# Value projection of head pairs 2 and 3 computed from float32r high and low parts of the weights and the transposed context

A Trainium2 kernel in raw Bass, reviewed for correctness before it was run.

## The reference

~~~python
import numpy as np
import jax
import jax.numpy as jnp
def _softmax(x, axis=-1):
    return jax.nn.softmax(x, axis=axis)
def _gelu(x):
    return jax.nn.gelu(x, approximate=True)
def _silu(x):
    return jax.nn.silu(x)
def _sigmoid(x):
    return jax.nn.sigmoid(x)
def _layernorm(x, axis=-1, eps=1e-05):
    m = jnp.mean(x, axis=axis, keepdims=True)
    v = jnp.var(x, axis=axis, keepdims=True)
    return (x - m) / jnp.sqrt(v + eps)
def _scatter_add(tgt, idx, src, axis=0):
    return tgt.at[idx].add(src)
def _segment_sum(src, seg, n):
    return jax.ops.segment_sum(src, seg, n)
kernel_name = 'mk_flamingo_gated_d1_seqx_r4_1e13eb'
def setup_inputs(seed: int=0):
    np.random.seed(seed)
    _w = jnp.asarray
    def _rec_inputs():
        import jax
        import jax.numpy as jnp
        _rk = jax.random.key(seed)
        x = -0.0002928 + 1 * jax.random.normal(jax.random.fold_in(_rk, 1), (2, 1024, 256), jnp.float32)
        _lenS = 1024 - jax.random.randint(jax.random.fold_in(_rk, 7), (2,), 0, max(1, 1024 // 4) + 1, jnp.int32)
        _lenS2 = 77 - jax.random.randint(jax.random.fold_in(_rk, 8), (2,), 0, max(1, 77 // 4) + 1, jnp.int32)
        _ctx_1024P = jax.random.normal(jax.random.fold_in(_rk, 11), (2, 16, 256), jnp.float32)
        _ctx_1024c = jax.random.dirichlet(jax.random.fold_in(_rk, 511), 0.3 * jnp.ones((16,), jnp.float32), (2, 77))
        _ctx_1024t = jnp.einsum('bsk,bkd->bsd', _ctx_1024c, _ctx_1024P)
        _ctx_1024t = _ctx_1024t * jax.lax.rsqrt(jnp.mean(jnp.square(_ctx_1024t)) + 1e-12) * 0.953939
        ctx_1024 = -1.52775e-05 + 0.999936 * (_ctx_1024t + 0.3 * jax.random.normal(jax.random.fold_in(_rk, 611), (2, 77, 256), jnp.float32))
        _g = jax.random.normal(jax.random.fold_in(_rk, 9001), (2, 1), jnp.float32)
        _g = jnp.sign(_g) * jnp.maximum(jnp.abs(_g), 1.0) + (_g == 0) * 1.0
        g_xattn = _g[0]
        g_ffn = _g[1]
        return (x, ctx_1024, g_xattn, g_ffn)
    x, ctx_1024, g_xattn, g_ffn = _rec_inputs()
    def _L0_xattn_setup():
        import jax, jax.numpy as jnp
        import numpy as np
        DIM = 256
        NUM_HEADS = 8
        HEAD_DIM = 64
        INNER = NUM_HEADS * HEAD_DIM
        key = jax.random.key(seed)
        ks = jax.random.split(key, 7)
        B, N, M = (8, 128, 1024)
        x = jax.random.normal(ks[0], (B, N, DIM), dtype=jnp.float32)
        context = jax.random.normal(ks[1], (B, M, DIM), dtype=jnp.float32)
        s_in = 1.0 / np.sqrt(DIM)
        s_inner = 1.0 / np.sqrt(INNER)
        Wq = jax.random.normal(ks[2], (DIM, INNER), dtype=jnp.float32) * s_in
        Wk = jax.random.normal(ks[3], (DIM, INNER), dtype=jnp.float32) * s_in
        Wv = jax.random.normal(ks[4], (DIM, INNER), dtype=jnp.float32) * s_in
        Wo = jax.random.normal(ks[5], (INNER, DIM), dtype=jnp.float32) * s_inner
        bo = jax.random.normal(ks[6], (DIM,), dtype=jnp.float32) * 0.01
        return {'x': x, 'context': context, 'Wq': Wq, 'Wk': Wk, 'Wv': Wv, 'Wo': Wo, 'bo': bo}
    _L0_xattn_all = _L0_xattn_setup()
    _L0_xattn_in = {k: v for k, v in _L0_xattn_all.items() if k in ('Wq', 'Wk', 'Wv', 'Wo', 'bo')}
    del _L0_xattn_all
    def _L0_ffn_setup():
        import jax, jax.numpy as jnp
        import numpy as np
        def fixed_quant(x, width, frac_width):
            scale = jnp.float32(2.0 ** frac_width)
            imax = jnp.float32(2 ** (width - 1) - 1)
            imin = jnp.float32(-2 ** (width - 1))
            return jnp.clip(jnp.round(x * scale), imin, imax) / scale
        IN_F, HID_F, OUT_F = (256, 1024, 256)
        B, S = (4, 512)
        ACT_Q = (8, 4)
        W_Q = (8, 6)
        BIAS_Q = (8, 6)
        def quantized_linear(x, w, b):
            xq = fixed_quant(x, *ACT_Q)
            wq = fixed_quant(w, *W_Q)
            bq = fixed_quant(b, *BIAS_Q)
            return jnp.einsum('bsi,oi->bso', xq, wq) + bq
        def quantized_relu(x):
            return jax.nn.relu(fixed_quant(x, *ACT_Q))
        key = jax.random.key(seed)
        k_x, k_w1, k_b1, k_w2, k_b2 = jax.random.split(key, 5)
        x = jax.random.normal(k_x, (B, S, IN_F), dtype=jnp.float32)
        w1 = jax.random.normal(k_w1, (HID_F, IN_F), dtype=jnp.float32) / np.sqrt(IN_F)
        b1 = jax.random.normal(k_b1, (HID_F,), dtype=jnp.float32) / np.sqrt(IN_F)
        w2 = jax.random.normal(k_w2, (OUT_F, HID_F), dtype=jnp.float32) / np.sqrt(HID_F)
        b2 = jax.random.normal(k_b2, (OUT_F,), dtype=jnp.float32) / np.sqrt(HID_F)
        return {'x': x, 'w1': w1, 'b1': b1, 'w2': w2, 'b2': b2}
    _L0_ffn_all = _L0_ffn_setup()
    _L0_ffn_in = {k: v for k, v in _L0_ffn_all.items() if k in ('w1', 'b1', 'w2', 'b2')}
    del _L0_ffn_all
    return {'x': x, 'ctx_1024': ctx_1024, 'g_xattn': g_xattn, 'g_ffn': g_ffn, 'L0_xattn_Wq': _L0_xattn_in['Wq'], 'L0_xattn_Wk': _L0_xattn_in['Wk'], 'L0_xattn_Wv': _L0_xattn_in['Wv'], 'L0_xattn_Wo': _L0_xattn_in['Wo'], 'L0_xattn_bo': _L0_xattn_in['bo'], 'L0_ffn_w1': _L0_ffn_in['w1'], 'L0_ffn_b1': _L0_ffn_in['b1'], 'L0_ffn_w2': _L0_ffn_in['w2'], 'L0_ffn_b2': _L0_ffn_in['b2']}
def reference(x, ctx_1024, g_xattn, g_ffn, L0_xattn_Wq, L0_xattn_Wk, L0_xattn_Wv, L0_xattn_Wo, L0_xattn_bo, L0_ffn_w1, L0_ffn_b1, L0_ffn_w2, L0_ffn_b2):
    import jax
    import jax.numpy as jnp
    def _L0_xattn_ref(x, context, Wq, Wk, Wv, Wo, bo):
        import jax, jax.numpy as jnp
        import numpy as np
        DIM = 256
        NUM_HEADS = 8
        HEAD_DIM = 64
        INNER = NUM_HEADS * HEAD_DIM
        B, N, _ = x.shape
        M = context.shape[1]
        scale = HEAD_DIM ** (-0.5)
        q = (x @ Wq).reshape(B, N, NUM_HEADS, HEAD_DIM).transpose(0, 2, 1, 3)
        k = (context @ Wk).reshape(B, M, NUM_HEADS, HEAD_DIM).transpose(0, 2, 1, 3)
        v = (context @ Wv).reshape(B, M, NUM_HEADS, HEAD_DIM).transpose(0, 2, 1, 3)
        attn = jax.nn.softmax(jnp.einsum('bhnd,bhmd->bhnm', q, k) * scale, axis=-1)
        out = jnp.einsum('bhnm,bhmd->bhnd', attn, v)
        out = out.transpose(0, 2, 1, 3).reshape(B, N, INNER)
        return out @ Wo + bo
    def _L0_ffn_ref(x, w1, b1, w2, b2):
        import jax, jax.numpy as jnp
        import numpy as np
        def fixed_quant(x, width, frac_width):
            scale = jnp.float32(2.0 ** frac_width)
            imax = jnp.float32(2 ** (width - 1) - 1)
            imin = jnp.float32(-2 ** (width - 1))
            return jnp.clip(jnp.round(x * scale), imin, imax) / scale
        IN_F, HID_F, OUT_F = (256, 1024, 256)
        B, S = (4, 512)
        ACT_Q = (8, 4)
        W_Q = (8, 6)
        BIAS_Q = (8, 6)
        def quantized_linear(x, w, b):
            xq = fixed_quant(x, *ACT_Q)
            wq = fixed_quant(w, *W_Q)
            bq = fixed_quant(b, *BIAS_Q)
            return jnp.einsum('bsi,oi->bso', xq, wq) + bq
        def quantized_relu(x):
            return jax.nn.relu(fixed_quant(x, *ACT_Q))
        h = quantized_linear(x, w1, b1)
        h = quantized_relu(h)
        out = quantized_linear(h, w2, b2)
        return out
    x = x + jnp.tanh(g_xattn[0]) * _L0_xattn_ref(_layernorm(x, axis=-1), ctx_1024, L0_xattn_Wq, L0_xattn_Wk, L0_xattn_Wv, L0_xattn_Wo, L0_xattn_bo)
    x = x + jnp.tanh(g_ffn[0]) * _L0_ffn_ref(_layernorm(x, axis=-1), L0_ffn_w1, L0_ffn_b1, L0_ffn_w2, L0_ffn_b2)
    return x
_drawn_inputs = setup_inputs
def setup_inputs(seed=0):
    import zlib
    import numpy as np
    out = dict(_drawn_inputs(seed))
    spreads = {}
    factors = {'L0_xattn_bo': 4.159}
    for name, (base, spread) in spreads.items():
        noise = np.random.default_rng([zlib.crc32(name.encode()), seed]).standard_normal(out[name].shape)
        drawn = base * np.exp(spread * noise) if base else spread * noise
        out[name] = jnp.asarray(drawn.astype(out[name].dtype))
    for name, factor in factors.items():
        out[name] = (out[name] * factor).astype(out[name].dtype)
    return out
~~~

## The kernel before

This version passed the check below.

Parts that the change does not touch are left out, as marked.

~~~python
from contextlib import ExitStack
import concourse.bass as bass
from concourse import mybir
ALU = mybir.AluOpType
ACT = mybir.ActivationFunctionType
AX = mybir.AxisListType
F32 = mybir.dt.float32
BF16 = mybir.dt.bfloat16
F32R = mybir.dt.float32r
I8 = mybir.dt.int8
P = 128
B, N, D = 2, 1024, 256
M = 77
H, HD = 8, 64
INNER = H * HD
F = 1024
DK = D // P
PAIRS = H // 2
HALF = H // 2 * M
HM = H * M
MP = 2 * M
MW = 80
HMP = H * MW
MC = HMP // P
FC = F // P
TB = N // P
TILES = B * TB
TP = TILES // 2
SCALE = float(HD) ** -0.5
EPS = 1e-5
AQ, WQ = 16.0, 64.0
WARM = 7
FIRST_OF = tuple(range(0, TILES, 2))
BIAS_IN = {TILES - 5: (TILES - 9, TILES - 8), TILES - 4: (TILES - 7, TILES - 6), TILES - 3: (TILES - 5, TILES - 4),
           TILES - 2: (TILES - 3,), TILES - 1: (TILES - 2,)}
K_LAST = TILES - 4
HEAD0 = 1
WIN = 32
FLANK = WIN // 2
WINDOWS = HMP // 2 // WIN
EVEN = ((0, 0), (1, 0), (2, 0), (3, 1)), ((4, 1), (5, 2), (2, 1), (7, 2)), ((8, 3), (9, 3), (6, 2), (7, 3))
ODD = ((2, 0), (3, 1), (0, 0), (1, 0)), ((2, 1), (7, 2), (4, 1), (5, 2)), ((6, 2), (7, 3), (8, 3), (9, 3))
assert HEAD0 + M <= MW and HMP % P == 0 and 2 * MW == 5 * WIN and P == 4 * WIN
PARTS = ((0, 0), (0, 1), (1, 0))
LOW_FROM_PSUM = (3,)
LOW_FIRST = ((0, 0), (1, 0), (0, 1))
def flamingo_kernel(nc, x, ctx_in, g_xattn, g_ffn, wq, wk, wv, wo, bo, w1, b1, w2, b2, out):
    x_v = x.rearrange("b (j p t) d -> p b j t d", p=P, t=2)
    out_v = out.rearrange("b (j p t) d -> p b j t d", p=P, t=2)
    with ExitStack() as stack:
        def sb(name, shape, dt=F32):
            return stack.enter_context(nc.sbuf_tensor(name, shape, dt))
        def ps(name, shape):
            return stack.enter_context(nc.psum_tensor(name, shape, F32))
        def sem(name):
            return stack.enter_context(nc.semaphore(name))
        def words_of(name, shape):
            with nc.sbuf_tensor(name + "_words", shape, F32R) as words:
# ... lines 59 to 61 left out
        ctx_sb = sb("ctx_sb", [M, B, D])
        wq_words, wq_sb = words_of("wq_sb", [P, DK, INNER])
        wk_sb = sb("wk_sb", [P, DK, INNER])
        wv_sb = sb("wv_sb", [P, DK, INNER])
        wo_sb = sb("wo_sb", [P, PAIRS, D])
        w1_sb = sb("w1_sb", [P, FC, D])
        w2_sb = sb("w2_sb", [P, DK, F])
        bo_sb = sb("bo_sb", [1, D])
        bo_parts = sb("bo_parts", [1, 2, D], F32R)
        g_sb = sb("g_sb", [P, 2])
        b1_sb = sb("b1_sb", [P, FC])
        b2_sb = sb("b2_sb", [P, D])
        ident = sb("ident", [P, P])
        ident_r = sb("ident_r", [P, P], F32R)
        ident_b = sb("ident_b", [P, P], BF16)
        minus_ident = sb("minus_ident", [P, P], F32R)
        mhalf = sb("mhalf", [P, 4])
        ctxT = sb("ctxT", [P, DK, MP])
        wqT = sb("wqT", [P, PAIRS, D])
        kT = sb("kT", [P, PAIRS, MP])
        vz = sb("vz", [P, B, PAIRS, FLANK + MW + FLANK])
        a_sb = sb("a_sb", [P, 2, B, DK, HM], F32R)
        u_sb = sb("u_sb", [P, 2, B * MC, D], F32R)
        a1_whole = sb("a1_whole", [P, DK, HM])
        u_whole = sb("u_whole", [P, 2, 2 * D])
        w1q = sb("w1q", [P, FC, D], I8)
        w2q = sb("w2q", [P, DK, F], I8)
        w1T = sb("w1T", [P, DK, F], BF16)
        w2T = sb("w2T", [P, FC, D], BF16)
        b1q = sb("b1q", [P, FC], I8)
        b1z = sb("b1z", [P, FC])
        b2q = sb("b2q", [P, D], I8)
        b2_gated = sb("b2_gated", [P, D])
        tg = sb("tg", [P, 2])
        st1 = sb("st1", [P, TILES, 6])
        mv1 = sb("mv1", [P, TILES, 2])
        ve1 = sb("ve1", [P, TILES])
# ... lines 99 to 130 left out
        OWN_BANK = {3: h_ps[:, 1, 0:D], 4: h_ps[:, 0, 0:D]}
# ... lines 132 to 146 left out
        a_banks = {(0, 0): of_ps, (1, 0): sc_ps, (0, 1): tr_banks, (1, 1): h_ps}
        def a_psum_of(c, half, b):
            return a_banks[c, half][:, :, 0:2 * MP].rearrange("p q (j b m) -> p q j b m", j=2, b=B)[:, :, :, b, :]
        def a_part(a, half):
            return a.rearrange("p (q j m) -> p q j m", q=2, m=M)[:, :, 2 * half:2 * half + 2, :]
        a_units = ((0, 0), (1, 0), (0, 1), (1, 1))
        def u_of(b, n, part):
            first, end = ((0, 2), (3, 5), (2, 3))[n]
            return u_sb[:, part, MC * b + first:MC * b + end, :].rearrange("p c n -> p (c n)")
        u_banks = {(0, 0): h_ps[:, 0, :], (0, 1): h_ps[:, 1, :], (0, 2): ffn_ps,
                   (1, 0): h_ps[:, 0, :], (1, 1): h_ps[:, 1, :], (1, 2): ffn_ps}
        x_in = [sem(f"x_in{j}") for j in range(5)]
        ctx_in_sb = sem("ctx_in_sb")
        wk_in = [sem(f"wk_in{c}") for c in range(DK)]
        wq_in, wv_in, wo_in, w1_in, w2_in = (sem(n) for n in (
            "wq_in", "wv_in", "wo_in", "w1_in", "w2_in"))
        g_in, bo_in, b1_in, b2_in = sem("g_in"), sem("bo_in"), sem("b1_in"), sem("b2_in")
        zeroed, ident_set, consts, vz_zero, pad_set = (sem(n) for n in (
            "zeroed", "ident_set", "consts", "vz_zero", "pad_set"))
        ctxT_psum, ctxT_ready = sem("ctxT_psum"), sem("ctxT_ready")
        k_psum, k01_ready, k23_ready = sem("k_psum"), sem("k01_ready"), sem("k23_ready")
        wqT_psum, wqT_even, wqT_odd = sem("wqT_psum"), sem("wqT_even"), sem("wqT_odd")
        a_psum, a_high, a_ready = sem("a_psum"), sem("a_high"), sem("a_ready")
        a1_copied, a1_high, a1_low = sem("a1_copied"), sem("a1_high"), sem("a1_low")
        u_copied, u_low_pool = sem("u_copied"), sem("u_low_pool")
        v_psum, v01_ready, v23_ready = sem("v_psum"), sem("v01_ready"), sem("v23_ready")
        u_psum, u_high, u_ready = sem("u_psum"), sem("u_high"), sem("u_ready")
        u_rest, u_low_act = sem("u_rest"), sem("u_low_act")
        tg_ready, bo_high, bo_low, bo_rows = sem("tg_ready"), sem("bo_high"), sem("bo_low"), sem("bo_rows")
        w1_rounded, w2_rounded, wT_psum, w1T_ready, w2T_ready = (sem(n) for n in (
            "w1_rounded", "w2_rounded", "wT_psum", "w1T_ready", "w2T_ready"))
        b1_step, b1_ready, b2_step, b2_ready = sem("b1_step"), sem("b1_ready"), sem("b2_step"), sem("b2_ready")
        st1_done, mv1_ready, ve1_ready, rstd1_ready = (sem(n) for n in (
            "st1_done", "mv1_ready", "ve1_ready", "rstd1_ready"))
        xT_rest = sem("xT_rest")
        xn_first, xn_ready, xT_psum, xT_high, xT_ready = sem("xn_first"), sem("xn_ready"), sem("xT_psum"), sem("xT_high"), sem("xT_ready")
        scores_ready, max_ready, centered, exp_done = sem("scores_ready"), sem("max_ready"), sem("centered"), sem("exp_done")
        den_ready, rden_ready, probs_ready = sem("den_ready"), sem("rden_ready"), sem("probs_ready")
        pT_rest = sem("pT_rest")
# ... lines 186 to 196 left out
        def live(T):
            return 0 <= T < TILES
        def centred(T, bank):
            return 2 * T + bank + 1 if T < 2 else T + 3
        @block.sync
        def _(sp):
# ... lines 203 to 205 left out
            sp.dma_start(x_sb[:, 0:2, :], x_v[:, 0, 0, :, :]).then_inc(x_in[0], 16)
            sp.dma_start(wv_sb[:, :, :], wv.rearrange("(c p) n -> p c n", p=P)).then_inc(wv_in, 16)
            sp.dma_start(x_sb[:, 2:4, :], x_v[:, 0, 1, :, :]).then_inc(x_in[1], 16)
            sp.dma_start(x_sb[:, 4:6, :], x_v[:, 0, 2, :, :]).then_inc(x_in[2], 16)
# ... lines 210 to 230 left out
        def _(pool):
            nc.gpsimd.memset(ident[:, :], 0.0).then_inc(zeroed, 1)
            pool.wait_ge(zeroed, 1)
            nc.gpsimd.affine_select(out=ident[:, :], in_=ident[:, :], compare_op=ALU.not_equal, fill=1.0, base=0,
                                    pattern=[[-1, P]], channel_multiplier=1).then_inc(ident_set, 1)
            pool.wait_ge(ident_set, 1)
            nc.gpsimd.tensor_copy(ident_r[:, :], ident[:, :]).then_inc(consts, 1)
            nc.gpsimd.tensor_copy(ident_b[:, :], ident[:, :]).then_inc(consts, 1)
            nc.gpsimd.memset(mhalf[:, :], -0.5).then_inc(consts, 1)
            nc.gpsimd.tensor_scalar(minus_ident[:, :], ident[:, :], -1.0, 1.0, ALU.mult, ALU.mult).then_inc(consts, 1)
            def rstd_first(first, end):
                t = slice(first, end)
                pool.wait_ge(mv1_ready, end)
                if first == 0:
                    pool.wait_ge(consts, 3)
                nc.gpsimd.tensor_scalar(ve1[:, t], mv1[:, t, 1], EPS, 1.0, ALU.add, ALU.mult).then_inc(ve1_ready, 1)
                pool.wait_ge(ve1_ready, len([T for T in FIRST_OF if T <= first]))
                nc.gpsimd.tensor_tensor(rstd1[:, t], ve1[:, t], mhalf[:, 0:end - first], ALU.pow).then_inc(rstd1_ready, end - first)
            def softmax_scale(T):
                pool.wait_ge(rden_ready, T + 1)
                nc.gpsimd.tensor_tensor(probs_v(T), probs_v(T), rden[:, T % 2, :].unsqueeze(2).to_broadcast([P, H, M]),
                                        ALU.mult).then_inc(probs_ready, 1)
            def normalise_second(T):
                i = T % 2
                if T == TILES - 1:
                    pool.wait_ge(ve2_dve, 2)
                else:
                    pool.wait_ge(mv2_ready, T + 1)
                    variance_second(T)
                nc.gpsimd.tensor_tensor(rstd2[:, i, :], ve2[:, i, :], mhalf[:, 0:1], ALU.pow).then_inc(rstd2_ready, 1)
                if T + 2 == TILES - 1:
                    softmax_scale(T + 2)
                pool.wait_ge(rstd2_ready, T + 1)
                if T >= 2:
                    pool.wait_ge(yT_psum, T - 1)
                nc.gpsimd.tensor_scalar(yq[:, i, :], x_sb[:, T, :], nm2[:, i, 0:1], rstd2[:, i, 0:1],
                                        ALU.add, ALU.mult).then_inc(yq_ready, 1)
            def variance_second(T):
                i = T % 2
                nc.gpsimd.tensor_scalar(ve2[:, i, :], mv2[:, i, 1:2], EPS, 1.0 / (AQ * AQ), ALU.add, ALU.mult).then_inc(ve2_ready, 1)
                nc.gpsimd.tensor_scalar(nm2[:, i, :], mv2[:, i, 0:1], -1.0, 1.0, ALU.mult, ALU.mult).then_inc(ve2_ready, 1)
                pool.wait_ge(ve2_ready, 2 * T + 2)
            def a1_parts(c):
                pool.wait_ge(a1_copied, 3 + c)
                nc.gpsimd.tensor_copy(a_sb[:, 0, 1, c, :], a1_whole[:, c, :]).then_inc(a1_high, 1)
                pool.wait_ge(a1_high, c + 1)
                nc.gpsimd.tensor_tensor(a_sb[:, 1, 1, c, :], a1_whole[:, c, :], a_sb[:, 0, 1, c, :].bitcast(F32),
                                        ALU.subtract).then_inc(a1_low, 1)
            def u_low(b, n):
                pool.wait_ge(u_high, 3 * b + n + 1)
                pool.wait_ge(u_copied, 1 if b == 0 else 2 + n)
                nc.gpsimd.tensor_tensor(u_of(b, n, 1), u_whole[:, n, :], u_of(b, n, 0).bitcast(F32),
                                        ALU.subtract).then_inc(u_low_pool, 1)
            def bias_parts():
                pool.wait_ge(bo_in, 16)
                nc.gpsimd.tensor_copy(bo_parts[:, 0, :], bo_sb[:, :]).then_inc(bo_high, 1)
                pool.wait_ge(bo_high, 1)
                nc.gpsimd.tensor_tensor(bo_parts[:, 1, :], bo_sb[:, :], bo_parts[:, 0, :].bitcast(F32),
                                        ALU.subtract).then_inc(bo_low, 1)
            def bias_rows(b):
                if b == 0:
                    pool.wait_ge(bo_low, 1)
                    pool.wait_ge(u_ready, 1)
                else:
                    pool.wait_ge(u_low_pool, 2)
                nc.gpsimd.tensor_copy(u_sb[0:1, :, MC * b, :], bo_parts[:, :, :].bitcast(F32)).then_inc(bo_rows, 1)
            def hidden_widen(k, n):
                p, half = k // 2, k % 2
                pool.wait_ge(hid_rounded, 2 * k + 1 + n if k <= K_LAST else K_LAST + k + 2)
                c = 4 * half + 2 * n
                nc.gpsimd.tensor_copy(hid[:, p, c:c + 2, :, :].rearrange("p c i r -> p (c i r)"),
                                      hid_q[:, (2 * k + n) % 4, :]).then_inc(hid_ready, 1)
            def hidden_bias():
                pool.wait_ge(b1_in, 16)
                nc.gpsimd.tensor_scalar(b1q[:, :], b1_sb[:, :], WQ, 1.0, ALU.mult, ALU.mult).then_inc(b1_step, 1)
                pool.wait_ge(b1_step, 1)
                nc.gpsimd.tensor_scalar(b1z[:, :], b1q[:, :], AQ / WQ, 1.0, ALU.mult, ALU.mult).then_inc(b1_ready, 1)
            def output_bias():
                pool.wait_ge(b2_in, 16)
                nc.gpsimd.tensor_scalar(b2q[:, :], b2_sb[:, :], WQ, 1.0, ALU.mult, ALU.mult).then_inc(b2_step, 1)
                pool.wait_ge(b2_step, 1)
                pool.wait_ge(tg_ready, 1)
                nc.gpsimd.tensor_scalar(b2_gated[:, :], b2q[:, :], 1.0 / WQ, tg[:, 1:2], ALU.mult, ALU.mult).then_inc(b2_ready, 1)
            def add_bias(T):
                if T == 0:
                    pool.wait_ge(b2_ready, 1)
                pool.wait_ge(yq_ready, T + 1)
                nc.gpsimd.tensor_tensor(x_sb[:, T, :], x_sb[:, T, :], b2_gated[:, :], ALU.add).then_inc(bias_added, 1)
            rstd_first(0, 2)
            a1_parts(0)
            bias_parts()
            softmax_scale(0)
            u_low(0, 1)
            bias_rows(0)
            rstd_first(2, 4)
            hidden_bias()
            for s in range(TILES):
                if 1 <= s <= 4:
                    softmax_scale(s + 1)
                if live(s - 1):
                    normalise_second(s - 1)
                if live(s + 2) and not 1 <= s <= 4:
                    softmax_scale(s + 1)
                if s == 0:
                    a1_parts(1)
                if s % 2 == 1 and s < TILES - 4:
                    rstd_first(s + 3, s + 5)
                if s == 1:
# ... lines 339 to 354 left out
        def _(act):
            def xT_copy(T):
                act.wait_ge(xT_psum, T + 1)
                nc.scalar.copy(xT[:, T % 2, 0, :, :].rearrange("p c n -> p (c n)"), xT_of(T)).then_inc(xT_high, 1)
            def xT_low_copy(T):
                act.wait_ge(xT_rest, T - 2)
                nc.scalar.copy(xT[:, T % 2, 1, :, :].rearrange("p c n -> p (c n)"), xT_of(T)).then_inc(xT_ready, 1)
            def minus_centred(T):
                act.wait_ge(mv1_ready, T + 1)
# ... lines 364 to 370 left out
            def a_copy(n):
                c, half = a_units[n]
                act.wait_ge(a_psum, n + 1)
                nc.scalar.copy(a_part(a_sb[:, 0, 0, c, :], half), a_psum_of(c, half, 0)).then_inc(a_high, 1)
            def a1_copy(n):
                c, half = a_units[n]
                act.wait_ge(a_psum, n + 1)
                if half == 1:
                    act.wait_ge(a_ready, n + 1)
                nc.scalar.copy(a_part(a1_whole[:, c, :], half), a_psum_of(c, half, 1)).then_inc(a1_copied, 1)
            def u_copy_whole(b, n):
                act.wait_ge(u_psum, 3 * b + n + 1)
                if (b, n) == (1, 1):
                    act.wait_ge(u_low_pool, 1)
                nc.scalar.copy(u_whole[:, n, :], u_banks[b, n]).then_inc(u_copied, 1)
            def u_copy(b, n):
                act.wait_ge(u_psum, 3 * b + n + 1)
                nc.scalar.copy(u_of(b, n, 0), u_banks[b, n]).then_inc(u_high, 1)
            def u_low_copy():
                act.wait_ge(u_rest, 1)
                nc.scalar.copy(u_of(1, 2, 1), u_banks[1, 2]).then_inc(u_low_act, 1)
            def pT_copy(T):
                act.wait_ge(pT_psum, T + 1)
                nc.scalar.copy(pT[:, T % 2, 0, :], pT_ps).then_inc(pT_high, 1)
            def pT_low_copy(T):
                act.wait_ge(pT_rest, 1 + LOW_FROM_PSUM.index(T))
                nc.scalar.copy(pT[:, T % 2, 1, :], pT_ps).then_inc(pT_low, 1)
            def hidden_round(k, n):
                p, half = k // 2, k % 2
# ... lines 400 to 418 left out
                for h in halves:
                    nc.scalar.activation(dst[:, 1024 * h:1024 * h + 1024], src[:, 1024 * h:1024 * h + 1024], ACT.Copy,
                                         scale=WQ).then_inc(done, 1)
            def w1T_copy():
                act.wait_ge(wT_psum, 1)
                src = wT_ps.bitcast(I8).rearrange("p (n c) -> p c n", c=DK)
                for c in range(DK):
                    nc.scalar.activation(w1T[:, c, :], src[:, c, :], ACT.Copy, scale=1 / WQ).then_inc(w1T_ready, 1)
            def w2T_copy():
                act.wait_ge(wT_psum, 2)
                src = wT_ps.bitcast(I8).rearrange("p (q n e) -> p e q n", q=4, e=2)
                dst = w2T[:, :, :].rearrange("p (q e) n -> p e q n", e=2)
                for e in range(2):
                    nc.scalar.activation(dst[:, e, :, :], src[:, e, :, :], ACT.Copy, scale=1 / (WQ * AQ)).then_inc(w2T_ready, 1)
            act.dma_start(ctx_sb[:, 1, :], ctx_in[1, :, :]).then_inc(ctx_in_sb, 16)
            act.dma_start(wk_sb[:, 1, :], wk[P:2 * P, :]).then_inc(wk_in[1], 16)
            act.wait_ge(ctxT_psum, 1)
            nc.scalar.copy(ctxT[:, :, :].rearrange("p c n -> p (c n)"), sc_ps[:, 0, 0:DK * MP]).then_inc(ctxT_ready, 1)
            act.wait_ge(k_psum, 1)
            nc.scalar.copy(kT[:, 0:2, :], k_banks[0][:, :, 0:MP]).then_inc(k01_ready, 1)
            for j in range(0, PAIRS, 2):
                act.wait_ge(wqT_psum, j + 1)
                nc.scalar.activation(wqT[:, j, :], q_banks[j], ACT.Copy, scale=-SCALE).then_inc(wqT_even, 1)
            a_copy(0)
            a1_copy(0)
            a_copy(1)
            a1_copy(1)
            a_copy(2)
            a_copy(3)
            for T in range(2):
                act.wait_ge(xT_psum, 2)
                nc.scalar.copy(xT[:, T, 0, :, :].rearrange("p c n -> p (c n)"), of_ps[:, 0, D * T:D * T + D]).then_inc(xT_high, 1)
            a1_copy(2)
            a1_copy(3)
            act.wait_ge(vz_zero, 1)
            act.wait_ge(v_psum, 1)
            nc.scalar.copy(values_of(0), values_psum(0)).then_inc(v01_ready, 1)
            minus_centred(2)
            act.wait_ge(v_psum, 2)
            nc.scalar.copy(values_of(1), values_psum(1)).then_inc(v23_ready, 1)
            exponentials(0)
            xT_copy(2)
# ... lines 461 to 524 left out
        def _(dve):
            nc.vector.memset(vz[:, :, :, :], 0.0).then_inc(vz_zero, 1)
            for i in range(2):
                pads = probs[:, i, :].rearrange("p (h m) -> p h m", m=MW)
                nc.vector.memset(pads[:, :, HEAD0 + M:MW], 0.0).then_inc(pad_set, 1)
                nc.vector.memset(pads[:, 1:H, 0:HEAD0], 0.0).then_inc(pad_set, 1)
                nc.vector.memset(pads[:, 0, 0:HEAD0], 1.0).then_inc(pad_set, 1)
            def stats_first(first, end):
                for T in range(first, end):
                    dve.wait_ge(x_in[min(T, TB) // 2], 16)
                    nc.vector.bn_stats(st1[:, T, :], x_sb[:, T, :]).then_inc(st1_done, 1)
                for T in range(first, end):
                    dve.wait_ge(st1_done, T + 1)
                    nc.vector.bn_aggr(mv1[:, T, :], st1[:, T, :]).then_inc(mv1_ready, 1)
            def maxima(T, banks):
                i, h = T % 2, slice(H // 2 * banks[0], H // 2 * banks[-1] + H // 2)
                dve.wait_ge(scores_ready, 2 * T + banks[-1] + 1)
                nc.vector.tensor_reduce(mx[:, i, h].rearrange("p (a h) -> p a h", a=len(banks)),
                                        sc_v[:, banks[0]:banks[-1] + 1, :, :], AX.X, ALU.max).then_inc(max_ready, 1)
            def subtract_maxima(T, banks):
                i, h = T % 2, slice(H // 2 * banks[0], H // 2 * banks[-1] + H // 2)
                dve.wait_ge(max_ready, 2 * T + banks[-1] + 1 if T < 2 else T + 3)
                if T >= 2:
                    dve.wait_ge(pT_psum, T - 1)
                nc.vector.tensor_tensor(probs_v(T)[:, h, :].rearrange("p (a h) m -> p a h m", a=len(banks)),
                                        sc_v[:, banks[0]:banks[-1] + 1, :, :],
                                        mx[:, i, h].rearrange("p (a h) -> p a h", a=len(banks)).unsqueeze(3)
                                        .to_broadcast([P, len(banks), H // 2, M]), ALU.subtract).then_inc(centered, 1)
            def center(T, banks=(0, 1)):
                maxima(T, banks)
                subtract_maxima(T, banks)
            def denominators(T):
                i = T % 2
                dve.wait_ge(exp_done, T + 1)
                nc.vector.tensor_reduce(den[:, i, :], probs_v(T), AX.X,
                                        ALU.add).then_inc(den_ready, 1)
                dve.wait_ge(den_ready, T + 1)
                nc.vector.reciprocal(rden[:, i, :], den[:, i, :]).then_inc(rden_ready, 1)
            def a_low(n):
                c, half = a_units[n]
                dve.wait_ge(a_high, n + 1)
                if half == 0:
                    dve.wait_ge(a1_copied, n + 1)
                nc.vector.tensor_tensor(a_part(a_sb[:, 1, 0, c, :], half), a_psum_of(c, half, 0),
                                        a_part(a_sb[:, 0, 0, c, :], half).bitcast(F32), ALU.subtract).then_inc(a_ready, 1)
            def u_low(b, n):
                dve.wait_ge(u_high, 3 * b + n + 1)
                nc.vector.tensor_tensor(u_of(b, n, 1), u_banks[b, n], u_of(b, n, 0).bitcast(F32), ALU.subtract).then_inc(u_ready, 1)
            def rowsT_low(T):
                i = T % 2
                dve.wait_ge(xT_high, T + 1)
                nc.vector.tensor_tensor(xT[:, i, 1, :, :].rearrange("p c n -> p (c n)"), xT_ps,
                                        xT[:, i, 0, :, :].rearrange("p c n -> p (c n)").bitcast(F32),
                                        ALU.subtract).then_inc(xT_ready, 1)
            def probsT_low(T):
                dve.wait_ge(pT_high, T + 1)
                if live(T + 3) and T + 3 not in OWN_BANK:
                    dve.wait_ge(xT_high, T + 4)
                nc.vector.tensor_tensor(pT[:, T % 2, 1, :], pT_ps, pT[:, T % 2, 0, :].bitcast(F32),
                                        ALU.subtract).then_inc(pT_low, 1)
            def residual(T):
                dve.wait_ge(attn_psum, T + 1)
                nc.vector.scalar_tensor_tensor(out=x_sb[:, T, :], in0=attn_ps, scalar=tg[:, 0:1], in1=x_sb[:, T, :],
                                               op0=ALU.mult, op1=ALU.add).then_inc(x1_ready, 1)
            def stats_second(T):
                dve.wait_ge(x1_ready, T + 1)
                nc.vector.bn_stats(st2[:, T % 2, :], x_sb[:, T, :]).then_inc(st2_done, 1)
                dve.wait_ge(st2_done, T + 1)
                nc.vector.bn_aggr(mv2[:, T % 2, :], st2[:, T % 2, :]).then_inc(mv2_ready, 1)
            def result(T):
                dve.wait_ge(bias_added, T + 1)
                dve.wait_ge(ffn_psum, T + 1)
                nc.vector.scalar_tensor_tensor(out=x_sb[:, T, :], in0=ffn_of(T), scalar=tg[:, 1:2], in1=x_sb[:, T, :],
                                               op0=ALU.mult, op1=ALU.add).then_inc(result_ready, 1)
            def hidden_round(k):
                dve.wait_ge(hid_psum, 2 * k + 2)
                if k == K_LAST + 1:
                    dve.wait_ge(hid_ready, 2 * K_LAST)
                else:
                    dve.wait_ge(hid_ready_dve, k - K_LAST)
                for c in range(2):
                    chunk = 4 * (k % 2) + 2 + c
                    ins = nc.vector.tensor_scalar(hid_q[:, (2 * k + 1) % 4, D * c:D * c + D], h_ps[:, 1, D * c:D * c + D],
                                                  b1z[:, chunk:chunk + 1], 0.0, ALU.add, ALU.max)
                ins.then_inc(hid_rounded_dve, 1)
            def hidden_widen(k, n):
                if k == K_LAST:
                    dve.wait_ge(hid_rounded, 2 * k + n + 1)
                else:
                    dve.wait_ge(hid_rounded_dve, k - K_LAST)
                c = 4 * (k % 2) + 2 * n
                nc.vector.tensor_copy(hid[:, k // 2, c:c + 2, :, :].rearrange("p c i r -> p (c i r)"),
                                      hid_q[:, (2 * k + n) % 4, :]).then_inc(hid_ready_dve, 1)
            for j in range(1, PAIRS, 2):
                dve.wait_ge(wqT_psum, j + 1)
                nc.vector.tensor_scalar(wqT[:, j, :], q_banks[j], -SCALE, 1.0, ALU.mult, ALU.mult).then_inc(wqT_odd, 1)
            dve.wait_ge(k_psum, 2)
            nc.vector.tensor_copy(kT[:, 2:4, :], k_banks[1][:, :, 0:MP]).then_inc(k23_ready, 1)
            stats_first(0, 2)
            for T in range(2):
                dve.wait_ge(mv1_ready, T + 1)
                nc.vector.tensor_scalar(xn[:, T, :], x_sb[:, T, :], mv1[:, T, 0:1], -1.0, ALU.subtract,
                                        ALU.mult).then_inc(xn_first, 1)
            for n in range(len(a_units)):
                a_low(n)
            dve.wait_ge(xT_high, 2)
            nc.vector.tensor_tensor(xT[:, :, 1, :, :].rearrange("p i c n -> p i (c n)"),
                                    of_ps[:, 0, :].rearrange("p (i n) -> p i n", i=2),
                                    xT[:, :, 0, :, :].rearrange("p i c n -> p i (c n)").bitcast(F32),
                                    ALU.subtract).then_inc(xT_ready, 2)
            stats_first(2, 3)
            center(0, (0,))
# ... lines 637 to 645 left out
            u_low(0, 2)
            dve.wait_ge(tg_ready, 1)
            for s in range(TILES):
                if live(s - 1):
# ... lines 650 to 668 left out
            last = (TILES - 1) % 2
            dve.wait_ge(mv2_ready, TILES)
            nc.vector.tensor_scalar(ve2[:, last, :], mv2[:, last, 1:2], EPS, 1.0 / (AQ * AQ), ALU.add, ALU.mult).then_inc(ve2_dve, 1)
            nc.vector.tensor_scalar(nm2[:, last, :], mv2[:, last, 0:1], -1.0, 1.0, ALU.mult, ALU.mult).then_inc(ve2_dve, 1)
            hidden_widen(K_LAST, 0)
            result(TILES - 6)
# ... lines 675 to 679 left out
            hidden_widen(K_LAST + 2, 1)
            result(TILES - 4)
            hidden_round(K_LAST + 3)
            hidden_widen(K_LAST + 3, 1)
            for T in range(TILES - 3, TILES):
                result(T)
        @block.tensor
        def _(pe):
            def warm_up(cols):
                nc.tensor.matmul(of_ps[:, 1, 0:cols], nc.const_aps.tensor(1.0, [P, P], BF16),
                                 nc.const_aps.tensor(1.0, [P, cols], BF16), start=True, stop=True)
            def keysT(w, done, pairs, bank):
                for j in pairs:
                    at = MP * (j % 2)
                    for c in range(DK):
                        ins = nc.tensor.matmul(bank[:, at:at + MP], w[:, c, P * j:P * j + P], ctxT[:, c, :],
                                               start=(c == 0), stop=(c == DK - 1))
                ins.then_inc(done, 1)
            def keys(c, pairs):
                for j in pairs:
                    ins = nc.tensor.matmul(k_banks[j // 2][:, j % 2, 0:MP], wk_sb[:, c, P * j:P * j + P], ctxT[:, c, :],
                                           start=(c == 0), stop=(c == DK - 1))
                if c == DK - 1:
                    ins.then_inc(k_psum, 1)
            def score_weights(c, half):
                for j in range(2 * half, 2 * half + 2):
                    for q in range(2):
                        rows, at = slice(HD * q, HD * q + HD), MP * (j % 2)
                        ins = nc.tensor.matmul(a_banks[c, half][:, q, at:at + MP], wqT[rows, j, P * c:P * c + P],
                                               kT[rows, j, :], start=True, stop=True, tile_position=(HD * q, 0))
                ins.then_inc(a_psum, 1)
            def output_window(b, q, w, j):
                rows, at = slice(HD * q, HD * q + HD), FLANK + WIN * w - MW * j
                chunk, row = (WINDOWS * q + w) // 4, WIN * ((WINDOWS * q + w) % 4)
                bank, col = ((0, 0), (0, D), (2, 0), (1, 0), (1, D))[chunk]
                two = w % 5 == 2
                start, stop = not two or j % 2 == 0, not two or j % 2 == 1
                return nc.tensor.matmul(u_banks[b, bank][row:row + WIN, col:col + D], vz[rows, b, j, at:at + WIN],
                                        wo_sb[rows, j, :], start=start, stop=stop,
                                        tile_position=(HD * q, row))
            def output_weights(b):
# ... lines 721 to 727 left out
                odd.then_inc(u_psum, 2)
            def subtract_high(bank, high, done):
                cols = high.shape[-1]
                nc.tensor.matmul(bank[:, 0:cols], minus_ident[:, :], high, start=False, stop=True,
# ... lines 732 to 831 left out
            def hidden(k):
# ... lines 833 to 838 left out
                for n in range(2):
# ... lines 840 to 849 left out
                    ins.then_inc(hid_psum, 1)
            def ffn_half(T, half):
                p, i = T // 2, T % 2
                k = 2 * p + half
# ... lines 854 to 895 left out
            warm_up(512)
            pe.wait_ge(ctxT_ready, 1)
            pe.wait_ge(wk_in[0], 16)
            keys(0, range(PAIRS))
# ... lines 900 to 914 left out
                    if (j, c) == (0, 1):
                        pe.wait_ge(k23_ready, 1)
                    score_weights(c, j)
            pe.wait_ge(a_ready, 1)
            pe.wait_ge(a1_copied, 1)
            for T in range(2):
                pe.wait_ge(xn_first, T + 1)
                for c in range(DK):
                    ins = nc.tensor.transpose(of_ps[:, 0, D * T + P * c:D * T + P * c + P].bitcast(F32R),
                                              xn_words[:, T, P * c:P * c + P], ident_r[:, :])
                ins.then_inc(xT_psum, 1)
            pe.wait_ge(wv_in, 16)
            keysT(wv_sb, v_psum, (0, 1), v_banks[0])
            pe.wait_ge(a_high, len(a_units))
            pe.wait_ge(a_ready, 2)
            pe.wait_ge(a1_copied, 2)
            scores(0)
            pe.wait_ge(a1_copied, 3)
            keysT(wv_sb, v_psum, (2, 3), v_banks[1])
            rowsT(2)
            pe.wait_ge(wo_in, 16)
            pe.wait_ge(v01_ready, 1)
            pe.wait_ge(a1_copied, 4)
            output_weights(0)
            scores(1)
            for s in range(TILES):
                if live(s + 3):
                    rowsT(s + 3)
                probsT(s)
                if s == 1:
                    weights1T()
                if s == 2:
                    pe.wait_ge(w1T_ready, 2)
                    output_weights(1)
                if s == 3:
                    output_weights_rest()
                if s >= 4:
# ... lines 952 to 981 left out
_INS = ['x', 'ctx_1024', 'g_xattn', 'g_ffn', 'L0_xattn_Wq', 'L0_xattn_Wk', 'L0_xattn_Wv', 'L0_xattn_Wo', 'L0_xattn_bo',
        'L0_ffn_w1', 'L0_ffn_b1', 'L0_ffn_w2', 'L0_ffn_b2']
_OUTS = [((2, 1024, 256), 'float32')]
def kernel(**inputs):
# ... lines 986 to 991 left out
    for name in _INS:
        a = _np.ascontiguousarray(inputs[name])
        arrays[f"in_{name}_dram"] = a
        args.append(nc.dram_tensor(f"in_{name}_dram", a.shape, _mybir.dt.from_np(a.dtype), kind="ExternalInput").ap())
    for i, (shape, dtype) in enumerate(_OUTS):
        dt = _mybir.dt.from_np(_np.dtype(dtype))
        args.append(nc.dram_tensor(f"out_{i}_dram", shape, dt, kind="ExternalOutput").ap())
# ... lines 999 to 1003 left out
~~~

## The change

The value projection of head pairs 2 and 3 moves from plain fp32 matmuls to float32r matmuls over split operands. Each operand is stored as a rounded high part plus a rounded remainder, and three products (high·high, high·low, low·high) accumulate in PSUM to keep close to fp32 accuracy. GpSimd splits the second half of `wv_sb`, ScalarE makes the high part of `ctxT`, and VectorE makes its low part. Four new semaphores order these steps ahead of the matmuls.

~~~diff
--- before.py
+++ after.py
@@ -76,8 +76,10 @@
         ident_b = sb("ident_b", [P, P], BF16)
         minus_ident = sb("minus_ident", [P, P], F32R)
         mhalf = sb("mhalf", [P, 4])
         ctxT = sb("ctxT", [P, DK, MP])
+        ctxT_r = sb("ctxT_r", [P, 2, DK, MP], F32R)
+        wv_r = sb("wv_r", [P, 2, DK, INNER], F32R)
         wqT = sb("wqT", [P, PAIRS, D])
         kT = sb("kT", [P, PAIRS, MP])
         vz = sb("vz", [P, B, PAIRS, FLANK + MW + FLANK])
         a_sb = sb("a_sb", [P, 2, B, DK, HM], F32R)
@@ -163,8 +165,9 @@
         g_in, bo_in, b1_in, b2_in = sem("g_in"), sem("bo_in"), sem("b1_in"), sem("b2_in")
         zeroed, ident_set, consts, vz_zero, pad_set = (sem(n) for n in (
             "zeroed", "ident_set", "consts", "vz_zero", "pad_set"))
         ctxT_psum, ctxT_ready = sem("ctxT_psum"), sem("ctxT_ready")
+        ctxT_high, ctxT_low, wv_high, wv_low = sem("ctxT_high"), sem("ctxT_low"), sem("wv_high"), sem("wv_low")
         k_psum, k01_ready, k23_ready = sem("k_psum"), sem("k01_ready"), sem("k23_ready")
         wqT_psum, wqT_even, wqT_odd = sem("wqT_psum"), sem("wqT_even"), sem("wqT_odd")
         a_psum, a_high, a_ready = sem("a_psum"), sem("a_high"), sem("a_ready")
         a1_copied, a1_high, a1_low = sem("a1_copied"), sem("a1_high"), sem("a1_low")
@@ -315,9 +318,17 @@
                 if T == 0:
                     pool.wait_ge(b2_ready, 1)
                 pool.wait_ge(yq_ready, T + 1)
                 nc.gpsimd.tensor_tensor(x_sb[:, T, :], x_sb[:, T, :], b2_gated[:, :], ALU.add).then_inc(bias_added, 1)
+            def value_weights_parts(half):
+                n = slice(2 * P * half, 2 * P * half + 2 * P)
+                pool.wait_ge(wv_in, 16)
+                nc.gpsimd.tensor_copy(wv_r[:, 0, :, n], wv_sb[:, :, n]).then_inc(wv_high, 1)
+                pool.wait_ge(wv_high, 1)
+                nc.gpsimd.tensor_tensor(wv_r[:, 1, :, n], wv_sb[:, :, n], wv_r[:, 0, :, n].bitcast(F32),
+                                        ALU.subtract).then_inc(wv_low, 1)
             rstd_first(0, 2)
+            value_weights_parts(1)
             a1_parts(0)
             bias_parts()
             softmax_scale(0)
             u_low(0, 1)
@@ -433,8 +444,10 @@
             act.dma_start(ctx_sb[:, 1, :], ctx_in[1, :, :]).then_inc(ctx_in_sb, 16)
             act.dma_start(wk_sb[:, 1, :], wk[P:2 * P, :]).then_inc(wk_in[1], 16)
             act.wait_ge(ctxT_psum, 1)
             nc.scalar.copy(ctxT[:, :, :].rearrange("p c n -> p (c n)"), sc_ps[:, 0, 0:DK * MP]).then_inc(ctxT_ready, 1)
+            act.wait_ge(ctxT_ready, 1)
+            nc.scalar.copy(ctxT_r[:, 0, :, :], ctxT[:, :, :]).then_inc(ctxT_high, 1)
             act.wait_ge(k_psum, 1)
             nc.scalar.copy(kT[:, 0:2, :], k_banks[0][:, :, 0:MP]).then_inc(k01_ready, 1)
             for j in range(0, PAIRS, 2):
                 act.wait_ge(wqT_psum, j + 1)
@@ -614,8 +627,11 @@
                     dve.wait_ge(hid_rounded_dve, k - K_LAST)
                 c = 4 * (k % 2) + 2 * n
                 nc.vector.tensor_copy(hid[:, k // 2, c:c + 2, :, :].rearrange("p c i r -> p (c i r)"),
                                       hid_q[:, (2 * k + n) % 4, :]).then_inc(hid_ready_dve, 1)
+            dve.wait_ge(ctxT_high, 1)
+            nc.vector.tensor_tensor(ctxT_r[:, 1, :, :], ctxT[:, :, :], ctxT_r[:, 0, :, :].bitcast(F32),
+                                    ALU.subtract).then_inc(ctxT_low, 1)
             for j in range(1, PAIRS, 2):
                 dve.wait_ge(wqT_psum, j + 1)
                 nc.vector.tensor_scalar(wqT[:, j, :], q_banks[j], -SCALE, 1.0, ALU.mult, ALU.mult).then_inc(wqT_odd, 1)
             dve.wait_ge(k_psum, 2)
@@ -694,8 +710,18 @@
                     for c in range(DK):
                         ins = nc.tensor.matmul(bank[:, at:at + MP], w[:, c, P * j:P * j + P], ctxT[:, c, :],
                                                start=(c == 0), stop=(c == DK - 1))
                 ins.then_inc(done, 1)
+            def values_by_parts(pairs, bank):
+                pe.wait_ge(ctxT_low, 1)
+                pe.wait_ge(wv_low, 1)
+                for j in pairs:
+                    at = MP * (j % 2)
+                    for p, q in PARTS:
+                        for c in range(DK):
+                            ins = nc.tensor.matmul(bank[:, at:at + MP], wv_r[:, p, c, P * j:P * j + P], ctxT_r[:, q, c, :],
+                                                   start=(c, p, q) == (0, *PARTS[0]), stop=(c, p, q) == (DK - 1, *PARTS[-1]))
+                ins.then_inc(v_psum, 1)
             def keys(c, pairs):
                 for j in pairs:
                     ins = nc.tensor.matmul(k_banks[j // 2][:, j % 2, 0:MP], wk_sb[:, c, P * j:P * j + P], ctxT[:, c, :],
                                            start=(c == 0), stop=(c == DK - 1))
@@ -929,9 +955,9 @@
             pe.wait_ge(a_ready, 2)
             pe.wait_ge(a1_copied, 2)
             scores(0)
             pe.wait_ge(a1_copied, 3)
-            keysT(wv_sb, v_psum, (2, 3), v_banks[1])
+            values_by_parts((2, 3), v_banks[1])
             rowsT(2)
             pe.wait_ge(wo_in, 16)
             pe.wait_ge(v01_ready, 1)
             pe.wait_ge(a1_copied, 4)
~~~

## The check

The check is the build for the chip, then a run in the instruction-level simulator with its race detector on. The run must end, and the outputs must be finite and agree with the reference within bounds. The ways it can end:

A. it passes
B. a data race: two accesses to the same memory (SBUF, PSUM or DRAM) that nothing orders, a PSUM bank conflict among them
C. a semaphore race: a wait that different increments can meet, or an increment or clear that is not ordered with a wait and can change what the wait sees
D. deadlock or hang: instructions wait on each other for ever, whether the build finds the cycle, the simulator stops, or the run times out
E. NaN or inf turns up in an output or on the way
F. wrong values: finite, but they differ from the reference by more than the check allows
G. a read of memory that was never written or still holds another tile's data, or an access out of bounds
H. the build refuses the kernel: no space, an operand or instruction that the hardware rules do not allow, or a check of the builder such as low-precision accumulation
I. the chip stops the program with an error

## The review, before the run

**`ctxT_r`.** ScalarE writes `ctxT`, waits on its own `ctxT_ready`, copies into `ctxT_r[:, 0, :, :]` and raises `ctxT_high`. VectorE runs `dve.wait_ge(ctxT_high, 1)` before it reads `ctxT` and the high part, so both writes are ordered before it. The PE waits `ctxT_low`, which VectorE raises after that wait, so the high part is covered by the chain. Nothing writes `ctxT` or `ctxT_r` again in the lines shown.

**`wv_r`.** GpSimd waits `wv_in` ≥ 16, and the single DMA into `wv_sb` gives exactly 16. It copies, waits `wv_high` ≥ 1, subtracts and raises `wv_low`. The same-engine read after write therefore has its semaphore. `value_weights_parts` is called once, so the literal 1 in both waits is exact.

**Coverage.** With `half` = 1 the slice is 256:512. Pairs 2 and 3 read columns 256:384 and 384:512. The unwritten columns 0:256 of `wv_r` are never read, because pairs 0 and 1 still use `keysT(wv_sb, v_psum, (0, 1), v_banks[0])`.

**Counts.** `v_psum` still rises once per call, from the last matmul of pair 3, so ScalarE's waits for 1 and 2 keep their meaning. The four new semaphores each receive one increment.

**PSUM.** For each pair, `start` is true only at (c, p, q) = (0, 0, 0) and `stop` only at (1, 1, 0). These are the first and last of six matmuls. Pair 3's start clears bits over the whole bank, but pair 2's group is complete by then and its data stays, as the Trainium skill's PSUM page describes. Outputs are 154 columns at offsets 0 and 154, inside one bank. Reuse of the bank is still guarded by `pe.wait_ge(a1_copied, 3)`. `a1_copy(2)` itself waits `a_ready` ≥ 3, so the bank's earlier readers are done.

**Deadlock.**
- GpSimd reaches the new work after `rstd_first(0, 2)`, which needs `mv1_ready` = 2 from VectorE.
- VectorE gets there after `ctxT_high`, `wqT_psum` and `k_psum`, all fed by PE and ScalarE work that precedes the new PE waits.
- `ctxT_high` needs only `ctxT_psum`.
- `scores(0)` comes before the new waits, and nothing GpSimd needs before `wv_low` comes from PE work after them.
- The `wv_sb` load is the second transfer in the SP code shown. No cycle appears.

**Build rules.** Both matmul operands are F32R, and their producers write F32R outputs, as the passing `a_sb` code does on ScalarE, VectorE and GpSimd. The moving size 154 and its offsets, multiples of 154 elements, are even. The PSUM offset is 616 bytes, a multiple of 8. The bitcast of a strided F32R slice has a precedent in `a_low`. Shapes agree: [128, 2, 256] on GpSimd and [128, 2, 154] on ScalarE and VectorE.

**Space.** `ctxT_r` takes 2·2·154·4 = 2,464 bytes per partition and `wv_r` takes 2·2·512·4 = 8,192, together 10,656. The visible tensors and `x_sb` sum to about 132 KB. Adding sizes inferred from use (`hid` about 32 KB, `pT` 10 KB, `probs` 5 KB, `xT` 4 KB and smaller ones) gives roughly 195 to 199 KB before the change. The new total is about 206 to 210 KB against about 212,800 usable bytes. It appears to fit, but some allocations are hidden.

**Numerics.** The `PARTS` pairs index (weight part, context part) and give hh, hl and lh. Only low·low and the rounding of the remainders are lost, which is the approximation already used for `a_sb` and `u_sb`. A rare flip at a rounding step of the quantised FFN would be no worse than what the earlier version risks.

**Least trusted place.** The SBUF budget deserves the least trust, since the lines with the remaining allocations are not shown. Next come the float32r operand rules for this new 154-column shape.

Chances: A 90%, B 2%, C 1%, D 1%, E 0.5%, F 1.5%, G 0.5%, H 3%, I 0.5%.

Forecast: A

## The result

The version passed the check. It also gave the right result on a Trainium2 chip.

## An earlier try

An earlier version of this change failed with a data race:

~~~text
PsumBankConflict: PSUM bank conflict (core 0): PE WRITE(sc_ps) and the earlier Activation READ(sc_ps) both use PSUM bank 0, partitions 0-31, and nothing orders them: the earlier instruction is Activation instruction #4 and engine PE is only synchronized with Activation instructions through #3. Two engines may not access one 2048-byte PSUM bank within the same 32-partition quadrant at the same time, reads included and whether or not their bytes overlap (here partitions 0-127 on Activation and 0-127 on PE): the bank is one single-ported RAM per partition and the hardware does not arbitrate. On trn2 the NEFF runs to completion and NRT reports TRAINIUM_NC_ERROR_TYPE_PSUM_COLLISION (NRT_EXEC_COMPLETED_WITH_ERR, code 1004), a colliding read can return corrupted data and a colliding Activation or DVE write is mostly dropped; measured for every pairing of a PE write, an Activation read or write and a DVE read or write in one block, clean across quadrants and across banks. Order the two with a semaphore wait, or put them on different banks. (neuron-cc's scheduler fences such pairs, in a pass concourse does not run; Tile serializes the accesses to each PSUM bank.)
[cut]
~~~

From that version to this one:

~~~diff
--- before.py
+++ after.py
@@ -439,19 +439,20 @@
                 act.wait_ge(wT_psum, 2)
                 src = wT_ps.bitcast(I8).rearrange("p (q n e) -> p e q n", q=4, e=2)
                 dst = w2T[:, :, :].rearrange("p (q e) n -> p e q n", e=2)
                 for e in range(2):
                     nc.scalar.activation(dst[:, e, :, :], src[:, e, :, :], ACT.Copy, scale=1 / (WQ * AQ)).then_inc(w2T_ready, 1)
             act.dma_start(ctx_sb[:, 1, :], ctx_in[1, :, :]).then_inc(ctx_in_sb, 16)
             act.dma_start(wk_sb[:, 1, :], wk[P:2 * P, :]).then_inc(wk_in[1], 16)
             act.wait_ge(ctxT_psum, 1)
             nc.scalar.copy(ctxT[:, :, :].rearrange("p c n -> p (c n)"), sc_ps[:, 0, 0:DK * MP]).then_inc(ctxT_ready, 1)
-            nc.scalar.copy(ctxT_r[:, 0, :, :].rearrange("p c n -> p (c n)"), sc_ps[:, 0, 0:DK * MP]).then_inc(ctxT_high, 1)
+            act.wait_ge(ctxT_ready, 1)
+            nc.scalar.copy(ctxT_r[:, 0, :, :], ctxT[:, :, :]).then_inc(ctxT_high, 1)
             act.wait_ge(k_psum, 1)
             nc.scalar.copy(kT[:, 0:2, :], k_banks[0][:, :, 0:MP]).then_inc(k01_ready, 1)
             for j in range(0, PAIRS, 2):
                 act.wait_ge(wqT_psum, j + 1)
                 nc.scalar.activation(wqT[:, j, :], q_banks[j], ACT.Copy, scale=-SCALE).then_inc(wqT_even, 1)
             a_copy(0)
             a1_copy(0)
             a_copy(1)
             a1_copy(1)
~~~

## Which parts matter

Each of these was run through the same check:

- the change without its part at lines 319 to 320 (from `rstd_first(0, 2)`) of the kernel before: deadlocked ("DeadlockException: Deadlock detected! / simulate(): machine quiescent with 43 timeline(s) still parked — deadlock: /   core 0 I-114: parked on SemWait { wait: SyncWait { sync_type: semaphore, id: 178, ant_name: Some("rden_ready"), wait_mode: sem_ge_imm, wait_value: Some(1), wait_reg: None }, receive_overhead_ns: 35 }")
- the change without its part at lines 698 to 933 (from `def keys(c, pairs):`) of the kernel before: passed the check

## Why

The change is safe because every part of the new buffers that is read is written once, each reader waits on the last writer's semaphore, and no PSUM bank is read for longer than before.

**The high part of `ctxT`.** This is where the earlier try failed. There, a second ScalarE copy read `sc_ps[:, 0, 0:DK * MP]` after `ctxT_ready` had already been raised by the first copy. In the lines shown, `pe.wait_ge(ctxT_ready, 1)` is the PE's only wait on ScalarE before `keys(0, range(PAIRS))`; the wait on `wk_in[0]` is for a load. The tool reported `PE WRITE(sc_ps) and the earlier Activation READ(sc_ps) both use PSUM bank 0`, with the PE synchronised through Activation #3 while the read was #4.

In other words, `ctxT_ready` had also been the release of that bank, and the new read came after the release. The present version reads SBUF instead: `nc.scalar.copy(ctxT_r[:, 0, :, :], ctxT[:, :, :])`. The last ScalarE read of the bank at that point is again the one that raises `ctxT_ready`. Which PE write collided is not settled, because the allocations and several PE lines are left out.

Since the new copy reads what the previous ScalarE instruction wrote, `act.wait_ge(ctxT_ready, 1)` stands between them. Dropping that wait would leave a same-engine read after write with no semaphore (not run).

**The low parts.** VectorE waits `ctxT_high` before subtracting. GpSimd waits `wv_high` between its copy and its subtraction. The PE waits `ctxT_low` and `wv_low`, each raised after a wait on the matching high part, so both parts of both operands are covered.

**Progress.** The call `value_weights_parts(1)` stands before `softmax_scale(0)` in the GpSimd program. With the part at `rstd_first(0, 2)` left out, the PE's `pe.wait_ge(wv_low, 1)` has no increment left to meet it, and the run deadlocked. The printed wait on `rden_ready` ≥ 1 fits `softmax_scale(0)`, which can be traced back through the code:

- On the PE, `values_by_parts` stands after `scores(0)` and is parked, so `v_psum` stays at 1.
- On ScalarE, `act.wait_ge(v_psum, 2)` stands before `exponentials(0)`, so VectorE's `denominators(0)` gets no `exp_done` (the body of `exponentials` is left out; it is taken to raise that semaphore).
- On GpSimd, `softmax_scale(0)` waits for the `rden_ready` that VectorE would raise.

By the same chain, moving the call below `softmax_scale(0)` would close a ring: GpSimd would wait for `rden_ready` before reaching the work that lets the PE go on (not run). In its present place the waits on other engines or transfers ahead of its work are `mv1_ready` in `rstd_first(0, 2)` and `wv_in`.

**Accumulation.** `PARTS` gives high·high, weight-high·context-low and weight-low·context-high. Each pair runs six matmuls into one region. `start` is true only on the first and `stop` only on the last, so all three products add. Pair 3's matmuls follow pair 2's in program order. The Trainium skill's page on PSUM says a start clears status bits over the bank but leaves the data, so pair 2's sum survives. A `start` on `c == 0` alone, as in `keysT`, would restart the sum for each part and keep only the last product (not run).

**The half that is used.** `half` = 1 fills columns 256 to 511, exactly what pairs 2 and 3 read. Pairs 0 and 1 stay on `keysT(wv_sb, v_psum, (0, 1), v_banks[0])`.

**What the evidence does not settle.** With the part from `def keys(c, pairs):` left out, the fp32 matmuls return and the check still passes. The split is thus not needed for correctness. No run gives the error margin, the time gained or the SBUF left over.

## On a chip

The result states that this version also gave the right result on a Trainium2 chip, so its values are not left open by the simulator pass. Whether the new matmuls save time on a chip rests on nothing shown.

## The review in hindsight

The forecast of A was right. The deciding step was the deadlock check: "nothing GpSimd needs before `wv_low` comes from PE work after them". That is the right test for the placement of the new call, and the run without the GpSimd part deadlocked when `wv_low` was never raised.

One gap is real. The paragraph on `ctxT_r` followed the SBUF tensors but never asked which PSUM bank ScalarE had just released. The ScalarE copy before the new one reads `sc_ps[:, 0, 0:DK * MP]` and raises `ctxT_ready`, on which the PE waits before going on. Taking the high part from PSUM would have been a race, as the earlier try showed. The review did not say that the choice of `ctxT` as source is what keeps the version clear of that race.

The deadlock section also listed GpSimd's inputs without naming the chain from `v_psum` through `exponentials(0)` and `rden_ready` to `softmax_scale(0)`, which limits how late the call may stand.

The SBUF total was partly inferred from use and was marked as such; the build accepted it.

## What to carry to other kernels

When a second read is added after an instruction whose semaphore other engines wait on, check whether that semaphore also releases the source. If the source is a PSUM bank, read the SBUF copy instead, with a wait on the engine's own write, or move the release to the last reader, and check that readers of the bank on other engines are waited on too. When a new producer goes into an in-order engine program, list the waits ahead of it and follow each back to its raiser, to see that none depends on the consumer of the new data. In an accumulation over several products, check that `start` is set on the first matmul into each output region, or that an earlier `start` in the same bank and 32-partition quadrants has left that region's status bits clear, that it is set on no later one of that sum, and that no other sum is still open in the same bank and 32-partition quadrants when it is set.
